# Final combine: one tile per group of the weighted expert rows moved from the vector engine to the scalar and GpSimd engines

A Trainium2 kernel in raw Bass, reviewed for correctness before it was run.

## The reference

~~~python
import numpy as np
import jax
import jax.numpy as jnp
def _softmax(x, axis=-1):
    return jax.nn.softmax(x, axis=axis)
def _gelu(x):
    return jax.nn.gelu(x, approximate=True)
def _silu(x):
    return jax.nn.silu(x)
def _sigmoid(x):
    return jax.nn.sigmoid(x)
def _layernorm(x, axis=-1, eps=1e-05):
    m = jnp.mean(x, axis=axis, keepdims=True)
    v = jnp.var(x, axis=axis, keepdims=True)
    return (x - m) / jnp.sqrt(v + eps)
def _scatter_add(tgt, idx, src, axis=0):
    return tgt.at[idx].add(src)
def _segment_sum(src, seg, n):
    return jax.ops.segment_sum(src, seg, n)
kernel_name = 'mk_macaron_d1_jaxref_r4_67c260'
def setup_inputs(seed: int=0):
    np.random.seed(seed)
    _w = jnp.asarray
    def _L0_attn_setup():
        import jax, jax.numpy as jnp
        import numpy as np
        B, S, D, DI = (2, 1024, 256, 1024)
        def _gelu(x):
            return jax.nn.gelu(x, approximate=False)
        def _ln(x, g, b, eps=1e-05):
            mu = jnp.mean(x, axis=-1, keepdims=True)
            var = jnp.mean((x - mu) ** 2, axis=-1, keepdims=True)
            return (x - mu) / jnp.sqrt(var + eps) * g + b
        def _mlp(x, w1, b1, w2, b2):
            return _gelu(x @ w1 + b1) @ w2 + b2
        key = jax.random.key(seed)
        ks = jax.random.split(key, 16)
        s = 0.02
        def W(k, shape):
            return jax.random.normal(k, shape, dtype=jnp.float32) * s
        return {'x': jax.random.normal(ks[0], (B, S, D), dtype=jnp.float32), 'ln_g': jnp.ones((D,), jnp.float32), 'ln_b': jnp.zeros((D,), jnp.float32), 'h1_w1': W(ks[1], (D, DI)), 'h1_b1': jnp.zeros((DI,), jnp.float32), 'h1_w2': W(ks[2], (DI, D)), 'h1_b2': jnp.zeros((D,), jnp.float32), 'h2_w1': W(ks[3], (D, DI)), 'h2_b1': jnp.zeros((DI,), jnp.float32), 'h2_w2': W(ks[4], (DI, D)), 'h2_b2': jnp.zeros((D,), jnp.float32), 'fm_w1': W(ks[5], (D, DI)), 'fm_b1': jnp.zeros((DI,), jnp.float32), 'fm_w2': W(ks[6], (DI, D)), 'fm_b2': jnp.zeros((D,), jnp.float32)}
    _L0_attn_in = _L0_attn_setup()
    def _L0_ffn_setup():
        import jax, jax.numpy as jnp
        import numpy as np
        H = 256
        I = 128
        E = 64
        K = 2
        EPS = 1e-06
        CAP = 256
        def _rmsnorm(x, w, eps=EPS):
            v = jnp.mean(x.astype(jnp.float32) ** 2, axis=-1, keepdims=True)
            return (x.astype(jnp.float32) * jax.lax.rsqrt(v + eps)).astype(x.dtype) * w
        key = jax.random.key(seed)
        ks = jax.random.split(key, 8)
        B, S = (2, 1024)
        s_h = 1.0 / np.sqrt(H)
        s_i = 1.0 / np.sqrt(I)
        return {'hidden_states': jax.random.normal(ks[0], (B, S, H), jnp.float32), 'rms_w': jnp.ones((H,), jnp.float32), 'gate_w': jax.random.normal(ks[1], (E, H), jnp.float32) * s_h, 'w13': jax.random.normal(ks[2], (E, H, 2 * I), jnp.float32) * s_h, 'w2': jax.random.normal(ks[3], (E, I, H), jnp.float32) * s_i, 'sw_gate': jax.random.normal(ks[4], (H, I), jnp.float32) * s_h, 'sw_up': jax.random.normal(ks[5], (H, I), jnp.float32) * s_h, 'sw_down': jax.random.normal(ks[6], (I, H), jnp.float32) * s_i}
    _L0_ffn_in = _L0_ffn_setup()
    _d = {'L0_attn_x': _L0_attn_in['x'], 'L0_attn_ln_g': _L0_attn_in['ln_g'], 'L0_attn_ln_b': _L0_attn_in['ln_b'], 'L0_attn_h1_w1': _L0_attn_in['h1_w1'], 'L0_attn_h1_b1': _L0_attn_in['h1_b1'], 'L0_attn_h1_w2': _L0_attn_in['h1_w2'], 'L0_attn_h1_b2': _L0_attn_in['h1_b2'], 'L0_attn_h2_w1': _L0_attn_in['h2_w1'], 'L0_attn_h2_b1': _L0_attn_in['h2_b1'], 'L0_attn_h2_w2': _L0_attn_in['h2_w2'], 'L0_attn_h2_b2': _L0_attn_in['h2_b2'], 'L0_attn_fm_w1': _L0_attn_in['fm_w1'], 'L0_attn_fm_b1': _L0_attn_in['fm_b1'], 'L0_attn_fm_w2': _L0_attn_in['fm_w2'], 'L0_attn_fm_b2': _L0_attn_in['fm_b2'], 'L0_ffn_rms_w': _L0_ffn_in['rms_w'], 'L0_ffn_gate_w': _L0_ffn_in['gate_w'], 'L0_ffn_w13': _L0_ffn_in['w13'], 'L0_ffn_w2': _L0_ffn_in['w2'], 'L0_ffn_sw_gate': _L0_ffn_in['sw_gate'], 'L0_ffn_sw_up': _L0_ffn_in['sw_up'], 'L0_ffn_sw_down': _L0_ffn_in['sw_down']}
    _x0 = _d['L0_attn_x']
    _d['L0_attn_x'] = jax.random.normal(jax.random.fold_in(jax.random.key(seed), 1), (8, 1024, 256), dtype=_x0.dtype)
    del _x0
    return _d
def reference(L0_attn_x, L0_attn_ln_g, L0_attn_ln_b, L0_attn_h1_w1, L0_attn_h1_b1, L0_attn_h1_w2, L0_attn_h1_b2, L0_attn_h2_w1, L0_attn_h2_b1, L0_attn_h2_w2, L0_attn_h2_b2, L0_attn_fm_w1, L0_attn_fm_b1, L0_attn_fm_w2, L0_attn_fm_b2, L0_ffn_rms_w, L0_ffn_gate_w, L0_ffn_w13, L0_ffn_w2, L0_ffn_sw_gate, L0_ffn_sw_up, L0_ffn_sw_down):
    def _L0_attn_ref(x, ln_g, ln_b, h1_w1, h1_b1, h1_w2, h1_b2, h2_w1, h2_b1, h2_w2, h2_b2, fm_w1, fm_b1, fm_w2, fm_b2):
        import jax, jax.numpy as jnp
        import numpy as np
        B, S, D, DI = (2, 1024, 256, 1024)
        def _gelu(x):
            return jax.nn.gelu(x, approximate=False)
        def _ln(x, g, b, eps=1e-05):
            mu = jnp.mean(x, axis=-1, keepdims=True)
            var = jnp.mean((x - mu) ** 2, axis=-1, keepdims=True)
            return (x - mu) / jnp.sqrt(var + eps) * g + b
        def _mlp(x, w1, b1, w2, b2):
            return _gelu(x @ w1 + b1) @ w2 + b2
        n = _ln(x, ln_g, ln_b)
        W1 = _mlp(n, h1_w1, h1_b1, h1_w2, h1_b2)
        W2 = _mlp(n, h2_w1, h2_b1, h2_w2, h2_b2)
        W3 = jnp.einsum('bzn,bsn->bzs', W1, W2)
        W3 = jnp.tril(W3)
        t = jnp.einsum('bzs,bsm->bzm', W3, n)
        t = _ln(_gelu(t), ln_g, ln_b)
        x1 = x + t
        out = x + _mlp(_ln(x1, ln_g, ln_b), fm_w1, fm_b1, fm_w2, fm_b2)
        return out
    def _L0_ffn_ref(hidden_states, rms_w, gate_w, w13, w2, sw_gate, sw_up, sw_down):
        import jax, jax.numpy as jnp
        import numpy as np
        H = 256
        I = 128
        E = 64
        K = 2
        EPS = 1e-06
        CAP = 256
        def _rmsnorm(x, w, eps=EPS):
            v = jnp.mean(x.astype(jnp.float32) ** 2, axis=-1, keepdims=True)
            return (x.astype(jnp.float32) * jax.lax.rsqrt(v + eps)).astype(x.dtype) * w
        B, S, Hh = hidden_states.shape
        residual = hidden_states
        x = _rmsnorm(hidden_states, rms_w).reshape(-1, Hh)
        T = x.shape[0]
        logits = x.astype(jnp.float32) @ gate_w.astype(jnp.float32).T
        probs = jax.nn.softmax(logits, axis=-1)
        topk_w, topk_ids = jax.lax.top_k(probs, K)
        topk_w = (topk_w / jnp.sum(topk_w, axis=-1, keepdims=True)).astype(x.dtype)
        flat_e = topk_ids.reshape(-1)
        order = jnp.argsort(flat_e)
        se = flat_e[order]
        tok = order // K
        counts = jax.ops.segment_sum(jnp.ones_like(se, jnp.int32), se, num_segments=E)
        starts = jnp.cumsum(counts) - counts
        pos = jnp.arange(se.shape[0]) - starts[se]
        pos_c = jnp.minimum(pos, CAP)
        buf = jnp.zeros((E, CAP + 1, Hh), x.dtype).at[se, pos_c].set(x[tok])
        xb = buf[:, :CAP]
        gu = jnp.einsum('ech,ehf->ecf', xb, w13)
        g, u = jnp.split(gu, 2, axis=-1)
        hact = jax.nn.silu(g) * u
        yb = jnp.einsum('eci,eih->ech', hact, w2)
        yb = jnp.concatenate([yb, jnp.zeros((E, 1, Hh), yb.dtype)], axis=1)
        y_slot = yb[se, pos_c]
        w_slot = topk_w.reshape(-1)[order]
        moe_out = jnp.zeros((T, Hh), x.dtype).at[tok].add(w_slot[:, None] * y_slot)
        shared = jax.nn.silu(x @ sw_gate) * (x @ sw_up) @ sw_down
        out = (moe_out + shared).reshape(B, S, Hh) + residual
        return out
    x = L0_attn_x
    x = x + 0.5 * _L0_ffn_ref(_layernorm(x, axis=-1), L0_ffn_rms_w, L0_ffn_gate_w, L0_ffn_w13, L0_ffn_w2, L0_ffn_sw_gate, L0_ffn_sw_up, L0_ffn_sw_down)
    x = x + _L0_attn_ref(_layernorm(x, axis=-1), L0_attn_ln_g, L0_attn_ln_b, L0_attn_h1_w1, L0_attn_h1_b1, L0_attn_h1_w2, L0_attn_h1_b2, L0_attn_h2_w1, L0_attn_h2_b1, L0_attn_h2_w2, L0_attn_h2_b2, L0_attn_fm_w1, L0_attn_fm_b1, L0_attn_fm_w2, L0_attn_fm_b2)
    x = x + 0.5 * _L0_ffn_ref(_layernorm(x, axis=-1), L0_ffn_rms_w, L0_ffn_gate_w, L0_ffn_w13, L0_ffn_w2, L0_ffn_sw_gate, L0_ffn_sw_up, L0_ffn_sw_down)
    return x
_drawn_inputs = setup_inputs
def setup_inputs(seed=0):
    import zlib
    import numpy as np
    out = dict(_drawn_inputs(seed))
    spreads = {'L0_attn_ln_g': (1.0, 0.2),
     'L0_attn_ln_b': (0.0, 0.1),
     'L0_attn_h1_b1': (0.0, 0.542),
     'L0_attn_h1_b2': (0.0, 0.348),
     'L0_attn_h2_b1': (0.0, 0.504),
     'L0_attn_h2_b2': (0.0, 0.296),
     'L0_attn_fm_b1': (0.0, 0.408),
     'L0_attn_fm_b2': (0.0, 0.1),
     'L0_ffn_rms_w': (1.0, 0.2)}
    factors = {}
    for name, (base, spread) in spreads.items():
        noise = np.random.default_rng([zlib.crc32(name.encode()), seed]).standard_normal(out[name].shape)
        drawn = base * np.exp(spread * noise) if base else spread * noise
        out[name] = jnp.asarray(drawn.astype(out[name].dtype))
    for name, factor in factors.items():
        out[name] = (out[name] * factor).astype(out[name].dtype)
    return out
~~~

## The kernel before

This version passed the check below.

Parts that the change does not touch are left out, as marked.

~~~python
from contextlib import ExitStack
import concourse.bass as bass
import numpy as np
from concourse import mybir
fp32 = mybir.dt.float32
bf16 = mybir.dt.bfloat16
u32 = mybir.dt.uint32
ALU = mybir.AluOpType
ACT = mybir.ActivationFunctionType
AX = mybir.AxisListType
ds = bass.ds
P = 128
D = 256
KD = D // P
SEQS, SEQ = 8, 1024
TOKENS = SEQS * SEQ
TILES = TOKENS // P
GT = 4
GROUPS = TILES // GT
GW = GT * P
EXPERTS, INNER, CAP = 64, 128, 256
CH = CAP // P
SLOTS = EXPERTS * CAP
LN_EPS, RMS_EPS = 1e-5, 1e-6
class Count:
# ... lines 26 to 37 left out
    def settle(self):
        self.eng.wait_ge(self.sem, self.first + self.n)
    def settle_alone(self):
        hold(self.eng, self.sem, self.first + self.n, self.passed)
# ... lines 42 to 44 left out
def keep_turning(pe, out, zeros, times):
    for _ in range(times):
        pe.matmul(out, zeros[:, 0:P], zeros[:, :], start=True, stop=True)
def rows(ap, g, tiles=GT):
    v = ap.rearrange("(g t p) n -> g p t n", t=tiles, p=P)
    return v[ds(g, 1), :, :, :].rearrange("a p t n -> p (a t) n")
class Semaphores:
# ... lines 52 to 54 left out
    def take(self, gathers, late):
# ... lines 56 to 60 left out
        if gathers:
            self.made += 1
            return self.outer.enter_context(self.nc.semaphore(f"gathers{self.made}"))
        if self.free:
            handle = self.free.pop()
        else:
            self.made += 1
            handle = self.outer.enter_context(self.nc.semaphore(f"signal{self.made}"))
# ... lines 69 to 83 left out
class Kit:
    def __init__(self, nc, ctx, outer, tag):
        self.nc, self.ctx, self.outer, self.tag = nc, ctx, outer, tag
    def sb(self, name, shape, dt=fp32):
        return self.ctx.enter_context(self.nc.sbuf_tensor(f"{self.tag}_{name}", shape, dt))
    def ps(self, name, shape, dt=fp32):
        return self.ctx.enter_context(self.nc.psum_tensor(f"{self.tag}_{name}", shape, dt))
    def sem(self, name, gathers=False, late=False):
        return self.outer.take(gathers, late)
class Early:
    N, GATHERED = 4, 2
    def __init__(self, nc, kit, w):
        self.w, at = w, nc.sbuf_top - 5 * 4096
        def tiles(name, shape):
            nonlocal at
            out = []
# ... lines 100 to 110 left out
def dispatch(nc, outer, tag, consts, routing, x, w, xn_d, base_d, home, early):
    RX, RN, RB, F = 6, 4, 5, 2
    with ExitStack() as ctx:
# ... lines 114 to 263 left out
        def _(act):
            def normalise(g):
# ... lines 266 to 269 left out
                for t in range(GT):
                    act.activation(base[g % RB][:, t, :], x_in[g % RX][:, t, :], ACT.Identity, bias=shift[s][:, 0, t:t + 1], scale=c[s][:, t:t + 1]).then_inc(based, 1)
                if g >= RN:
                    act.wait_ge(xn_stored[g % RN], 16 * (g // RN))
# ... lines 274 to 289 left out
            def tokens(g):
                s = g % F
                act.wait_ge(chosen_done, g + 1)
                if g >= F:
                    act.wait_ge(lists_added, g - F + 1)
                act.activation(token_of[s][:, :, :, 0, :], chosen[s][:, :, :, :], ACT.Copy, scale=consts["partition"][:, 0:1]).then_inc(token_ready, 1)
                for t in range(GT):
                    last = act.activation(token_of[s][:, :, t, 1, :], chosen[s][:, :, t, :], ACT.Copy, scale=float(g * GT + t))
                last.then_inc(token_ready, 1)
            normalise(0)
            act.wait_ge(gate_turned, 1)
            act.activation(gate[:, :, :], ps_t[0][:, 0:KD * EXPERTS].rearrange("p (k e) -> p k e", k=KD), ACT.Copy).then_inc(gate_ready, 1)
            normalise(1)
            copy_turned(0)
# ... lines 304 to 495 left out
def experts(nc, outer, tag, consts, routing, w, xn_d, y_d, home, early):
    R, F, X = 4, 2, 3
    fr = mybir.dt.float32r
    with ExitStack() as ctx:
# ... lines 500 to 561 left out
        def _(act):
            def round_weights(e):
# ... lines 564 to 567 left out
                if e >= F:
                    act.wait_ge(gate_up_ready, e - F + 1)
                act.activation(w13_hi[e % F][:, :, :], w13[e % R][:, :, :], ACT.Copy).then_inc(w_rounded, 1)
            def round_rows(e):
                act.wait_ge(turned, e + 1)
                if e >= X:
                    act.wait_ge(gate_up_ready, e - X + 1)
                act.activation(x_hi[e % X][:, :, :], ps_t[e % F][:, :, :], ACT.Copy).then_inc(x_rounded, 1)
            def gate(e):
                act.wait_ge(gate_up_ready, e + 1)
# ... lines 578 to 580 left out
            def copy_y(e):
                act.wait_ge(y_ready, e + 1)
                if e >= R:
                    act.wait_ge(y_stored[e % R], 16 * (e // R))
                act.activation(y[e % R][:, :, :], ps_y[e % F][:, :, :], ACT.Copy).then_inc(y_copied, 1)
            round_weights(0)
            round_rows(0)
# ... lines 588 to 684 left out
class Home:
    ROOM = 2048
# ... lines 687 to 696 left out
    def load(self, sp):
# ... lines 698 to 707 left out
        for row, name in ((self.g_row, "ln_g"), (self.b_row, "ln_b"), (self.b2_row, "fm_b2")):
            sp.dma_start(row[:, :], w[name].partition_broadcast(P)).then_inc(self.b_loaded, 16)
    def make_weights(self):
        fr = mybir.dt.float32r
        self.weights_at = -(-self.kit.nc.sbuf_base // 32) * 32
        self.w1 = [[self.kit.sb(f"w1_{m}_{part}", [P, KD, 1024], fr) for part in "hl"] for m in range(3)]
        self.w2 = [[self.kit.sb(f"w2_{m}_{part}", [P, 1024 // P, D], fr) for part in "hl"] for m in range(3)]
    def part(self, n, p):
        return (self.w1, self.w2)[n % 2][n // 2][p][:, :, :].rearrange("p a b -> p (a b)")
    def round(self, act, n):
        act.wait_ge(self.loaded[n], 16)
        act.activation(self.part(n, 0), self.room[:, n, :], ACT.Copy).then_inc(self.rounded, 1)
    def subtract(self, dve, n):
        dve.wait_ge(self.rounded, n + 1)
        dve.tensor_tensor(self.part(n, 1), self.room[:, n, :], self.part(n, 0).bitcast(fp32), ALU.subtract).then_inc(self.split, 1)
def attention_to_end(nc, outer, tag, consts, routing, home, w, base_d, y_d, base1_d, xs_d, meta_d, y2_d, out):
    fr = mybir.dt.float32r
    FC = 1024 // P
    RING, GELUS, PARTS, LAG = 3, 2, 3, 2
    H1, H2, FM = range(3)
    PER = 3 * FC
    HALVES = GROUPS
    XR = 4
    CB = GT // 2
    CW = CB * P
# ... lines 733 to 766 left out
    with ExitStack() as ctx:
# ... lines 768 to 810 left out
        work = [ps(f"work{s}", [P, GW]) for s in range(2)]
        def split_up(flat, first, count, size, form, **sizes):
            return [flat[:, first + s * size:first + (s + 1) * size].rearrange(form, **sizes) for s in range(count)]
        def flat(tile, form):
            return tile[:, :, :].rearrange(form)
        WR, YR, OR, EF, EX = 8, 8, 8, 2, 3
# ... lines 817 to 833 left out
            return nc.alloc_sbuf_tensor_at(f"final_{name}", shape, fp32, offset=at[0] - size)
        FR, FY, FF, FE, FS = 13, 4, 2, 4, 4
        sw_gate, sw_up, sw_down = over("sw_gate", [P, KD, INNER]), over("sw_up", [P, KD, INNER]), over("sw_down", [P, D])
        total = [over(f"total{s}", [P, GT, D]) for s in range(6)]
        halves = over("halves", [P, 2, TILES])
        f_scale, f_shift, f_work, f_odds = [over(name, [P, TILES]) for name in ("scale", "shift", "work", "odds")]
        total += [over("total6", [P, GT, D]), over("total7", [P, GT, D]), xn, t_rows]
        total = [tile[:, :, :] for tile in total + [w2_rows] + over_hid]
        y_rows = [over(f"y_rows{s}", [P, 2, GT, D]) for s in range(FY)]
        xg += [y_rows[2][:, s // 2, CH * (s % 2):CH * (s % 2 + 1), :] for s in range(4)]
        y += [y_rows[3][:, s // 2, CH * (s % 2):CH * (s % 2 + 1), :] for s in range(4)]
        xf = [over(f"xf{s}", [P, GT, D]) for s in range(FF)]
        xf_t = [over(f"xf_t{s}", [P, KD, GW]) for s in range(FF)]
        f_silu, f_hidden = [[over(f"{name}{s}", [P, GW]) for s in range(FF)] for name in ("silu", "hidden")]
        f_gate, f_up = [ring[0], ring[2]], [ring[1], acc[0]]
        f_down = [bank[:, :].rearrange("p (t d) -> p t d", t=2) for bank in (acc[1], acc[2])]
        def slot(g):
            return (g if g < FE else g - FE) % FF
        def f_turned_in(g):
            return acc[1:3] if g == 1 else work
        def over_by(g):
            if g < FE:
                return max(0, g - FF + 1)
            return FE if g < FE + FF else g - FF + 1
        def xn_of(h):
            return xn[:, :, :] if h < HALVES - 1 else xn_last
        def x1_of(j):
            return x1[:, j % XR, :, :]
        def total_of(g):
            return total[g % FR] if g < HALVES - 2 else x1_of(g)
        def z_of(j):
            return zn[:, j % 2, 0, :, :]
        def n_of(j):
            return zn[:, j % 2, 1, :, :]
        def state_of(j, chunk):
            return state[(2 * (j % 2) + chunk) % 2]
        base_loaded = [sem(f"base_loaded{s}") for s in range(XR)]
# ... lines 871 to 886 left out
        sw_loaded, total_loaded = sem("sw_loaded"), [sem(f"total_loaded{s}") for s in range(10)]
        y_rows_loaded, out_stored = [sem(f"y_rows_loaded{s}") for s in range(FY)], [sem(f"out_stored{s}") for s in range(FS)]
        odds_ready, f_step, f_scaled, halved = sem("odds_ready", late=True), sem("f_step", late=True), sem("f_scaled", late=True), sem("halved", late=True)
        last_weighed = sem("last_weighed", late=True)
# ... lines 891 to 918 left out
        def _(sp):
            FILLS = 16
            SPAN = SLOTS // FILLS // P
# ... lines 922 to 953 left out
                sp.dma_start(xg[e % YR], rows_of[e, :, :, :]).then_inc(slots_loaded[e % YR], 16)
            for j in range(HALVES):
                if 2 <= j:
                    store(j - 2)
                    if j + 2 < HALVES:
                        load_base(j + 2)
                if 2 <= j < 2 + FILLS // 2:
                    for n in range(2):
                        fill_zeros(y2_d[0:2 * TOKENS, :], 2 * (j - 2) + n, y2_zeroed)
            sp.wait_ge(added, 8 * HALVES)
            sp.wait_ge(t_step, 16 * (HALVES - 2) + 8)
            sp.wait_ge(x_stored[(HALVES - 4) % XR], 16 * (HALVES // XR))
            sp.wait_ge(x_stored[(HALVES - 3) % XR], 16 * (HALVES // XR))
            def load_total(g):
                if g >= FR:
                    sp.wait_ge(out_stored[(g - FR) % FS], 16 * ((g - FR) // FS + 1))
                sp.dma_start(total_of(g), rows(base1_d, g)).then_inc(total_landed(g)[0], 16)
            def store_out(g):
                sp.wait_ge(f_added, GT * (g + 1))
                sp.wait_ge(f_shared, 2 * (g + 1))
                if g >= FS:
                    sp.wait_ge(out_stored[g % FS], 16 * (g // FS))
                sp.dma_start(rows(out, g), total_of(g)).then_inc(out_stored[g % FS], 16)
            for e in range(WR):
                load_w13(e)
                load_w2(e)
            sp.wait_ge(hid_used, item(HALVES - 1, 2 * FC - 1) + 1)
            sp.wait_ge(x_stored[2], 16 * 3)
            for g in range(FE):
                load_total(g)
            sp.dma_start(sw_gate[:, :, :], w["sw_gate"].rearrange("(k p) n -> p k n", p=P)).then_inc(sw_loaded, 16)
            sp.dma_start(sw_up[:, :, :], w["sw_up"].rearrange("(k p) n -> p k n", p=P)).then_inc(sw_loaded, 16)
            sp.dma_start(sw_down[:, :], w["sw_down"]).then_inc(sw_loaded, 16)
            for h in (HALVES - 2, HALVES - 1):
                sp.wait_ge(*scattered(xs_scattered, h))
            for e in range(YR):
                load_slots(e)
            sp.wait_ge(y2_zeroed, 16 * FILLS)
            def load_y_rows(g):
                if g >= FY:
                    sp.wait_ge(f_added, GT * (g - FY + 1))
                for k in range(2):
                    sp.dma_start(y_rows[g % FY][:, k, :, :], rows(y2_d[k * TOKENS:(k + 1) * TOKENS, :], g)).then_inc(y_rows_loaded[g % FY], 16)
            for e in range(YR, EXPERTS + 3):
                if e < EXPERTS:
                    load_slots(e)
                    load_w13(e)
                if WR <= e - 3:
                    load_w2(e - 3)
                if e == YR + 1:
                    for h in (HALVES - 2, HALVES - 1):
                        sp.wait_ge(*scattered(meta_scattered, h))
                    sp.dma_start(who, meta_d[0:SLOTS, :].rearrange("(p e c) a -> p e (c a)", p=P, c=CH)).then_inc(who_loaded, 16)
                if e == EXPERTS - 18:
                    for h in range(HALVES - 2 - XR, HALVES - 2):
                        sp.wait_ge(x_stored[h % XR], 16 * (h // XR + 1))
                    sp.wait_ge(hid_used, item(HALVES, FC - 1) + 1)
                    load_total(FE)
                    load_total(FE + 1)
# ... lines 1013 to 1018 left out
            for g in range(GROUPS):
                if g >= FY:
                    store_out(g - FY)
                load_y_rows(g)
                if g > FY and g + FR - FY - 1 < HALVES - 2:
                    load_total(g + FR - FY - 1)
            for g in range(GROUPS - FY, GROUPS):
                store_out(g)
            for s in range(FS):
                sp.wait_ge(out_stored[s], 16 * len(range(s, GROUPS, FS)))
        @block.gpsimd
        def _(pool):
# ... lines 1031 to 1062 left out
            def counts(h):
                pool.wait_ge(either_ready, h + 1)
                pool.wait_ge(counted, 4 * h)
                for t in range(GT):
# ... lines 1067 to 1070 left out
                    pool.tensor_tensor(dst, src, either[:, t, :], ALU.add).then_inc(counted, 1)
            def scatter_rows(h, first=0, last=2 * GT):
                pool.wait_ge(slots_ready, 4 * (h + 1))
                if h < HALVES - 1:
                    pool.wait_ge(weighed, h + 1)
                else:
                    pool.wait_ge(last_weighed, GT)
                if h == 0:
                    pool.wait_ge(xs_zeroed, 16 * 16)
                for n in range(first, last):
# ... lines 1081 to 1084 left out
                    ).then_inc(xs_scattered[h % 2], 16)
            def scatter_meta(h, first=0, last=2 * GT):
                if h == 0:
                    pool.wait_ge(meta_filled, 16)
# ... lines 1089 to 1094 left out
            def sums(j):
# ... lines 1096 to 1098 left out
                for t in range(GT):
                    pool.tensor_tensor(xs[:, t, :], xs[:, t, :], zs[:, t, :], ALU.add).then_inc(sums_done, 1)
                pool.wait_ge(sums_done, 12 * j + 4)
                for t in range(GT):
                    pool.tensor_tensor(zs[:, t, :], zs[:, t, :], b_row[:, :], ALU.add).then_inc(sums_done, 1)
                for t in range(GT):
                    pool.tensor_tensor(xs[:, t, :], xs[:, t, :], b2_row[:, :], ALU.add).then_inc(sums_done, 1)
            def mask(j):
                for c in range(2):
# ... lines 1108 to 1149 left out
            counts(last - 1)
            scatter_rows(last - 1, 0, 4)
            out_roots(last)
            scatter_rows(last - 1, 4, 8)
            scatter_meta(last - 1, 0, 7)
            scatter_rows(last)
            scatter_meta(last - 1, 7, 8)
            scatter_meta(last)
            pool.wait_ge(who_loaded, 16)
            for e in range(EXPERTS):
                pool.wait_ge(y_copied, e + 1)
                for c in range(CH):
                    pool.indirect_dma_start(
                        out=y2_d, out_offset=bass.IndirectOffsetOnAxis(ap=who[:, e, c:c + 1], axis=0),
                        in_=y[e % OR][:, c, :], in_offset=None,
                    ).then_inc(y_stored[e % OR], 16)
            for s in range(OR):
                pool.wait_ge(y_stored[s], 16 * CH * (EXPERTS // OR))
        @block.scalar
        def _(act):
            act.activation(table_in[:, :], consts["partition"][:, :], ACT.Gelu)
            def turned_hi(j, what, dst, ready):
                for k in range(KD):
                    act.wait_ge(work_full[k], work_use(k, j, what) + 1)
                    act.activation(dst[0][:, k, :], work[k][:, :], ACT.Copy).then_inc(ready, 1)
            def chunk(j, pos):
                m, c, n = (pos // FC if j < HALVES else FM), pos % FC, item(j, pos)
                act.wait_ge(ring_full, n + 1)
                if n >= PARTS:
                    act.wait_ge(hid_used, n - PARTS + 1)
                act.activation(hid[n % PARTS][0][:, :], ring[n % RING][:, :], ACT.Gelu, bias=b1[:, m, c:c + 1])
                if n >= GELUS:
                    act.wait_ge(hid_ready, n - GELUS + 1)
                act.activation(gelu[n % GELUS][:, :], ring[n % RING][:, :], ACT.Gelu, bias=b1[:, m, c:c + 1]).then_inc(ring_free, 1)
            def normalise(h):
                now = slice(h * GT, (h + 1) * GT)
                a, b = affine[:, 1, now], affine[:, 2, now]
# ... lines 1187 to 1189 left out
                for t in range(GT):
                    act.activation(xn_of(h)[:, t, :], x1_of(h)[:, t, :], ACT.Identity, bias=b[:, t:t + 1], scale=a[:, t:t + 1]).then_inc(normed, 1)
            def base_rows(h):
                now = slice(h * GT, (h + 1) * GT)
                c, d = affine[:, 3, now], affine[:, 4, now]
                act.wait_ge(normed, GT * (h + 1))
                for t in range(GT):
                    xs = x1_of(h)[:, t, :]
                    act.activation(xs, xs, ACT.Identity, bias=d[:, t:t + 1], scale=c[:, t:t + 1]).then_inc(based, 1)
            def copy_turned(j):
                for k in range(KD):
                    act.wait_ge(work_full[k], work_use(k, j, TURN_X) + 1)
                    act.activation(xn_t[:, k, :], work[k][:, :], ACT.Copy).then_inc(x_turned, 1)
            def copy_scores(j):
                if j >= 2:
                    act.wait_ge(place_ready, j - 1)
                for c in range(2):
                    act.wait_ge(work_full[c], work_use(c, j, SCORES) + 1)
                    act.activation(scores[:, c, :], work[c][:, 0:CW + P], ACT.Copy).then_inc(scores_out, 1)
            def gelu_t(j):
                for c in range(2):
# ... lines 1211 to 1237 left out
            def f_normalise(g, t):
# ... lines 1239 to 1243 left out
                i = g * GT + t
                act.activation(xf[slot(g)][:, t, :], total_of(g)[:, t, :], ACT.Identity, bias=f_shift[:, i:i + 1], scale=f_scale[:, i:i + 1]).then_inc(f_normed, 1)
            def f_copy_turned(g):
                if over_by(g):
                    act.wait_ge(f_gate_up_ready, over_by(g))
                for k in range(KD):
                    act.wait_ge(f_turned, g + 1)
                    act.activation(xf_t[slot(g)][:, k, :], f_turned_in(g)[k][:, :], ACT.Copy).then_inc(xf_t_ready, 1)
            def f_silu_of(g):
                act.wait_ge(f_gate_up_ready, g + 1)
# ... lines 1254 to 1256 left out
            def weigh_shared(wt):
                for k in range(KD):
                    act.activation(wt[:, k, :], wt[:, k, :], ACT.Copy, scale=home.rms_column[:, k:k + 1]).then_inc(sw_weighed, 1)
            normalise(HALVES - 2)
            turned_hi(HALVES, TURN_M, m_t, m_hi)
# ... lines 1262 to 1274 left out
            def round_weights(e):
                act.wait_ge(w13_loaded[e % WR], 16 * (e // WR + 1))
                if e >= EF:
                    act.wait_ge(gate_up_ready, e - EF + 1)
                act.activation(w13_hi[e % EF], e_w13[e % WR], ACT.Copy).then_inc(we_rounded, 1)
            def round_rows(e):
                act.wait_ge(slots_turned, e + 1)
                if e >= EX:
                    act.wait_ge(gate_up_ready, e - EX + 1)
                act.activation(x_hi[e % EX], ps_t[e % EF], ACT.Copy).then_inc(xe_rounded, 1)
            def gate(e):
                act.wait_ge(gate_up_ready, e + 1)
# ... lines 1287 to 1289 left out
            def copy_y(e):
                act.wait_ge(y_ready, e + 1)
                if e >= OR:
                    act.wait_ge(y_stored[e % OR], 16 * CH * (e // OR))
                act.activation(y[e % OR], ps_y[e % EF], ACT.Copy).then_inc(y_copied, 1)
            round_weights(0)
            round_weights(1)
# ... lines 1297 to 1312 left out
            act.wait_ge(gap_done, HALVES)
            act.activation(f_odds[:, :], gap_all[:, :], ACT.Exp).then_inc(odds_ready, 1)
            f_silu_of(3)
            round_rows(0)
            round_rows(1)
            gate(0)
            round_rows(2)
            round_weights(2)
            for e in range(EXPERTS):
                if e + 3 < EXPERTS:
                    round_rows(e + 3)
                if e:
                    copy_y(e - 1)
                if e + 1 < EXPERTS:
                    gate(e + 1)
                if e + 3 < EXPERTS:
                    round_weights(e + 3)
                n = e - (EXPERTS - 14)
                if 0 <= n < 2 * GT:
                    f_normalise(FE + n // GT, n % GT)
                if e == EXPERTS - 4:
                    f_copy_turned(FE)
                if e == EXPERTS - 1:
                    f_copy_turned(FE + 1)
            copy_y(EXPERTS - 1)
            f_silu_of(FE)
            for t in range(GT):
                f_normalise(FE + 2, t)
            f_silu_of(FE + 1)
            f_copy_turned(FE + 2)
            for t in range(GT):
                f_normalise(FE + 3, t)
            for g in range(FE + 1, GROUPS):
                if g + 2 < GROUPS:
                    f_copy_turned(g + 2)
                if g + 3 < GROUPS:
                    for t in range(GT):
                        f_normalise(g + 3, t)
                if g + 1 < GROUPS:
                    f_silu_of(g + 1)
        @block.vector
        def _(dve):
            def add_first(j):
                x1 = x1_of(j)
                dve.wait_ge(base_loaded[j % XR], 16 * (j // XR + 1))
                dve.wait_ge(rows_loaded, 16 * 2 * GT * j)
                for t in range(GT):
                    dve.scalar_tensor_tensor(x1[:, t, :], ye[:, t, 0, :], routing["halves"][:, j * GT + t, 0:1], x1[:, t, :], ALU.mult, ALU.add).then_inc(added, 1)
            def add_second(j):
                x1 = x1_of(j)
                for t in range(GT):
                    dve.wait_ge(added, 8 * j + t + 1)
                    dve.scalar_tensor_tensor(x1[:, t, :], ye[:, t, 1, :], routing["halves"][:, j * GT + t, 1:2], x1[:, t, :], ALU.mult, ALU.add).then_inc(added, 1)
            def statistics(src, bn, mv, ready, j):
                for t in range(GT):
                    dve.bn_stats(bn[:, t, :], src[:, t, :]).then_inc(ready, 1)
                for t in range(GT):
                    dve.wait_ge(ready, 8 * j + t + 1)
                    dve.bn_aggr(mv[:, t, :], bn[:, t, :]).then_inc(ready, 1)
# ... lines 1372 to 1426 left out
            def slots(h):
# ... lines 1428 to 1435 left out
                dve.wait_ge(place_ready, h + 1)
                dve.tensor_scalar(kept[:, :, :], place[:, :, :], CAP - 1.0, None, ALU.min).then_inc(slot_step, 1)
                dve.tensor_scalar(second[:, :, :], place[:, :, :], float(P), None, ALU.is_ge).then_inc(slot_step, 1)
                dve.wait_ge(slot_step, first + 1)
                dve.scalar_tensor_tensor(late[:, :, :], place[:, :, :], float(CAP), spare_half[:, :, :], ALU.is_ge, ALU.mult).then_inc(slot_step, 1)
                dve.wait_ge(slot_step, first + 3)
                dve.scalar_tensor_tensor(slot_half[:, :, :], expert[:, :, :], float(P), kept[:, :, :], ALU.mult, ALU.add).then_inc(slot_step, 1)
                dve.scalar_tensor_tensor(meta_half[:, :, :], kept[:, :, :], float(SLOTS // P // 2), expert[:, :, :], ALU.mult, ALU.add).then_inc(slot_step, 1)
                dve.wait_ge(slot_step, first + 6)
                dve.scalar_tensor_tensor(slot_half[:, :, :], second[:, :, :], 0.5 - P, slot_half[:, :, :], ALU.mult, ALU.add).then_inc(slot_step, 1)
                dve.wait_ge(slot_step, first + 7)
                dve.scalar_tensor_tensor(meta_half[:, :, :], second[:, :, :], 0.5 - SLOTS / 2, meta_half[:, :, :], ALU.mult, ALU.add).then_inc(slot_step, 1)
                dve.wait_ge(slot_step, first + 8)
                dve.tensor_tensor(slot_half[:, :, :], slot_half[:, :, :], late[:, :, :], ALU.max).then_inc(slots_ready, 1)
                dve.wait_ge(slot_step, first + 9)
                dve.tensor_tensor(meta_half[:, :, :], meta_half[:, :, :], late[:, :, :], ALU.max).then_inc(slots_ready, 1)
                dve.wait_ge(slots_ready, 4 * h + 1)
# ... lines 1453 to 1519 left out
            def add_out(j, at, m):
                dve.wait_ge(sums_done, 12 * (j + 1))
                for k in range(2):
                    e = bank_use(at, m, k)
                    bank_summed(at, m, k)
                    xs = x1_of(j)[:, 2 * k:2 * k + 2, :]
                    dve.tensor_tensor(xs, xs, acc[e % 3][:, :].rearrange("p (t d) -> p t d", t=2), ALU.add).then_inc(acc_free, 1)
            def copy_w2_rows(j):
                for c in range(2 - j % 2):
# ... lines 1529 to 1604 left out
            def first_tile(t):
                rows_x = x1_of(0)[:, t, :]
                dve.wait_ge(first_rows[t], gathered + 16 * 2)
                dve.scalar_tensor_tensor(rows_x, ye[:, t, 0, :], routing["halves"][:, t, 0:1], rows_x, ALU.mult, ALU.add).then_inc(added, 1)
                dve.wait_ge(added, 2 * t + 1)
                dve.scalar_tensor_tensor(rows_x, ye[:, t, 1, :], routing["halves"][:, t, 1:2], rows_x, ALU.mult, ALU.add).then_inc(added, 1)
                dve.wait_ge(added, 2 * t + 2)
                dve.bn_stats(x_bn[:, t, :], rows_x).then_inc(x_stats, 1)
# ... lines 1613 to 1643 left out
            turned_lo(HALVES, TURN_M, m_t, 2 * last, m_hi, m_lo)
            def scale_rows(first, last, steps, scaled):
                now = slice(first * GT, last * GT)
                r1, a, b, c, d = [affine[:, i, now] for i in range(5)]
                dve.wait_ge(o_scaled, 3 * last)
# ... lines 1649 to 1656 left out
            def shares():
                dve.wait_ge(odds_ready, 1)
                dve.tensor_scalar(f_work[:, :], f_odds[:, :], 1.0, None, ALU.add).then_inc(f_step, 1)
                dve.wait_ge(f_step, 5)
                dve.reciprocal(f_work[:, :], f_work[:, :]).then_inc(f_step, 1)
                dve.wait_ge(f_step, 6)
                dve.tensor_scalar(halves[:, 0, :], f_work[:, :], 0.5, None, ALU.mult).then_inc(halved, 1)
                dve.wait_ge(halved, 1)
                dve.tensor_tensor(halves[:, 1, :], halves[:, 0, :], f_odds[:, :], ALU.mult).then_inc(halved, 1)
                dve.wait_ge(halved, 2)
            def f_shared_hidden(g):
                dve.wait_ge(f_silu_ready, g + 1)
                if over_by(g):
                    dve.wait_ge(f_down_ready, over_by(g))
                dve.tensor_tensor(f_hidden[slot(g)][:, :], f_silu[slot(g)][:, :], f_up[slot(g)][:, :], ALU.mult).then_inc(f_hidden_ready, 1)
            def f_add_shared(g, rows_first):
                dve.wait_ge(f_down_ready, g + 1)
                dve.wait_ge(f_normed, GT * (g + 1))
                if rows_first:
                    dve.wait_ge(f_added, GT * (g + 1))
                for k in range(2):
                    half = total_of(g)[:, 2 * k:2 * k + 2, :]
                    dve.scalar_tensor_tensor(half, f_down[k], 0.5, half, ALU.mult, ALU.add).then_inc(f_shared, 1)
            def f_add_rows(g, part, rows_first):
                xs, ys, tiles = total_of(g), y_rows[g % FY], (2 * part, 2 * part + 1)
                dve.wait_ge(y_rows_loaded[g % FY], 2 * 16 * (g // FY + 1))
                if rows_first:
                    dve.wait_ge(f_normed, GT * (g + 1))
                else:
                    dve.wait_ge(f_shared, 2 * g + part + 1)
                for t in tiles:
                    i = g * GT + t
                    dve.scalar_tensor_tensor(xs[:, t, :], ys[:, 0, t, :], halves[:, 0, i:i + 1], xs[:, t, :], ALU.mult, ALU.add).then_inc(f_first, 1)
                for t in tiles:
                    i = g * GT + t
                    dve.wait_ge(f_first, GT * g + t + 1)
                    dve.scalar_tensor_tensor(xs[:, t, :], ys[:, 1, t, :], halves[:, 1, i:i + 1], xs[:, t, :], ALU.mult, ALU.add).then_inc(f_added, 1)
            for c in range(FC):
                rest(HALVES, c)
                if c == 2:
                    scale_rows(0, FE, 0, 0)
                if c == 3:
                    choose(HALVES)
                if c == 4:
                    mark(last - 1)
                if c == 6:
                    places(HALVES)
                    slots(last - 1)
            add_out(last, HALVES, H1)
            out_statistics(last, HALVES, H1)
            def split_weights(e):
                dve.wait_ge(we_rounded, e + 1)
                if e >= EF:
                    dve.wait_ge(gate_up_ready, e - EF + 1)
# ... lines 1711 to 1723 left out
            for t in range(GT):
                dve.wait_ge(normed, GT * last + t + 1)
                dve.tensor_tensor(xn_of(last)[:, t, :], xn_of(last)[:, t, :], rms_w[:, :], ALU.mult).then_inc(last_weighed, 1)
            split_weights(1)
            choose(HALVES + 1)
# ... lines 1729 to 1744 left out
            f_shared_hidden(3)
            f_add_shared(2, rows_first=False)
            f_add_shared(3, rows_first=False)
            split_rows(0)
            split_rows(1)
            gated(0)
            split_rows(2)
            split_weights(2)
            for e in range(EXPERTS):
                if e + 3 < EXPERTS:
                    split_rows(e + 3)
                if e + 1 < EXPERTS:
                    gated(e + 1)
                if e + 3 < EXPERTS:
                    split_weights(e + 3)
                if e == 4:
                    scale_rows(FE, GROUPS, 2, 2)
                    shares()
            halves_due = [2] + [3 if i < 8 else 2 for i in range(GROUPS - FE - 1)]
            assert sum(halves_due) == 2 * GROUPS
            rows_done = 0
            f_shared_hidden(FE)
            for g, due in zip(range(FE, GROUPS), halves_due):
                if g + 1 < GROUPS:
                    f_shared_hidden(g + 1)
                    f_add_shared(g, rows_first=False)
                for n in range(rows_done, rows_done + due):
                    f_add_rows(n // 2, n % 2, rows_first=n // 2 >= GROUPS - 1)
                rows_done += due
            f_add_shared(GROUPS - 1, rows_first=True)
        @block.tensor
        def _(pe):
            TERMS = ((0, 0), (1, 0), (0, 1))
            def turn(src, emptied, count):
                for k in range(KD):
                    if emptied is not None:
                        pe.wait_ge(emptied, count + k + 1)
# ... lines 1782 to 1823 left out
            def turn_x(j, emptied, count):
                if j <= HALVES:
                    pe.wait_ge(weighed, j - 1)
                else:
                    pe.wait_ge(last_weighed, GT)
                for k in range(KD):
                    pe.wait_ge(emptied[k], count[k])
# ... lines 1831 to 1983 left out
            def f_down_of(g):
                pe.wait_ge(f_hidden_ready, g + 1)
                if g:
                    pe.wait_ge(f_shared, 2 * g)
                else:
                    pe.wait_ge(xf_t_ready, KD * 2)
# ... lines 1990 to 2031 left out
            def expert_down(e):
# ... lines 2033 to 2036 left out
                elif e == 0:
                    pe.wait_ge(f_shared, 2 * FE)
                for c in range(CH):
                    last = pe.matmul(ps_y[e % EF][:, c, :], e_hidden[e % EF][:, c * P:(c + 1) * P], e_w2[e % WR], start=True, stop=True)
# ... lines 2041 to 2099 left out
def build(nc, x, w, aw, out):
    with ExitStack() as outer, ExitStack() as ctx:
        xn_d = nc.dram_tensor("xn_rows", (TOKENS, D), fp32, kind="Internal").ap()
        base_d = nc.dram_tensor("base_rows", (TOKENS, D), fp32, kind="Internal").ap()
        y_d = nc.dram_tensor("expert_rows", (SLOTS + 1, D), fp32, kind="Internal").ap()
# ... lines 2105 to 2115 left out
        with ExitStack() as held:
# ... lines 2117 to 2125 left out
            base1_d = nc.dram_tensor("base1_rows", (TOKENS, D), fp32, kind="Internal").ap()
            xs_d = nc.dram_tensor("slot_rows", (SLOTS + 2 * TOKENS, D), fp32, kind="Internal").ap()
            meta_d = nc.dram_tensor("slot_ids", (SLOTS + 2 * TOKENS, 1), u32, kind="Internal").ap()
            y2_d = nc.dram_tensor("token_rows", (2 * TOKENS + SLOTS, D), fp32, kind="Internal").ap()
            attention_to_end(nc, signals, "attention", consts, routing, home, w, base_d, y_d, base1_d, xs_d, meta_d, y2_d, out_rows)
_FFN = ["rms_w", "gate_w", "w13", "w2", "sw_gate", "sw_up", "sw_down"]
_ATTN = ["x", "ln_g", "ln_b"] + [f"{m}_{p}" for m in ("h1", "h2", "fm") for p in ("w1", "b1", "w2", "b2")]
def kernel(**inputs):
# ... lines 2134 to 2137 left out
    def declare(prefix, names):
        aps = {}
        for name in names:
            a = np.ascontiguousarray(inputs[prefix + name])
            arrays[f"in_{prefix}{name}"] = a
            aps[name] = nc.dram_tensor(f"in_{prefix}{name}", a.shape, mybir.dt.from_np(a.dtype), kind="ExternalInput").ap()
        return aps
    aw, w = declare("L0_attn_", _ATTN), declare("L0_ffn_", _FFN)
    out = nc.dram_tensor("out", (SEQS, SEQ, D), fp32, kind="ExternalOutput").ap()
# ... lines 2147 to 2150 left out
~~~

## The change

The tail of the last feed-forward layer is bound by the vector engine, which adds two weighted expert rows into each of four tiles per group. The change takes the fourth tile of every group but the last off that engine. The scalar engine scales that tile's two rows in place by `halves`, and GpSimd adds them together and then into the total. The existing semaphores `odds_ready` and `last_weighed` are carried on for the new hand-offs, and the store and reload waits are recounted.

~~~diff
--- before.py
+++ after.py
@@ -848,8 +848,13 @@
         f_gate, f_up = [ring[0], ring[2]], [ring[1], acc[0]]
         f_down = [bank[:, :].rearrange("p (t d) -> p t d", t=2) for bank in (acc[1], acc[2])]
         def slot(g):
             return (g if g < FE else g - FE) % FF
+        halves_due = [2] + [3 if i < 8 else 2 for i in range(GROUPS - FE - 1)]
+        def groups_by(n):
+            return min(sum(halves_due[:n]) // 2, GROUPS - 1)
+        def tiles_added(g):
+            return (GT - 1) * (g + 1) + (g == GROUPS - 1)
         def f_turned_in(g):
             return acc[1:3] if g == 1 else work
         def over_by(g):
             if g < FE:
@@ -968,9 +973,11 @@
                 if g >= FR:
                     sp.wait_ge(out_stored[(g - FR) % FS], 16 * ((g - FR) // FS + 1))
                 sp.dma_start(total_of(g), rows(base1_d, g)).then_inc(total_landed(g)[0], 16)
             def store_out(g):
-                sp.wait_ge(f_added, GT * (g + 1))
+                sp.wait_ge(f_added, tiles_added(g))
+                if g < GROUPS - 1:
+                    sp.wait_ge(last_weighed, GT + 2 * (g + 1))
                 sp.wait_ge(f_shared, 2 * (g + 1))
                 if g >= FS:
                     sp.wait_ge(out_stored[g % FS], 16 * (g // FS))
                 sp.dma_start(rows(out, g), total_of(g)).then_inc(out_stored[g % FS], 16)
@@ -990,9 +997,10 @@
                 load_slots(e)
             sp.wait_ge(y2_zeroed, 16 * FILLS)
             def load_y_rows(g):
                 if g >= FY:
-                    sp.wait_ge(f_added, GT * (g - FY + 1))
+                    sp.wait_ge(f_added, tiles_added(g - FY))
+                    sp.wait_ge(last_weighed, GT + 2 * (g - FY + 1))
                 for k in range(2):
                     sp.dma_start(y_rows[g % FY][:, k, :, :], rows(y2_d[k * TOKENS:(k + 1) * TOKENS, :], g)).then_inc(y_rows_loaded[g % FY], 16)
             for e in range(YR, EXPERTS + 3):
                 if e < EXPERTS:
@@ -1164,8 +1172,16 @@
                         in_=y[e % OR][:, c, :], in_offset=None,
                     ).then_inc(y_stored[e % OR], 16)
             for s in range(OR):
                 pool.wait_ge(y_stored[s], 16 * CH * (EXPERTS // OR))
+            for g in range(GROUPS - 1):
+                t = GT - 1
+                first, second, row = y_rows[g % FY][:, 0, t, :], y_rows[g % FY][:, 1, t, :], total_of(g)[:, t, :]
+                pool.wait_ge(odds_ready, 1 + 2 * (g + 1))
+                pool.tensor_tensor(first, first, second, ALU.add).then_inc(last_weighed, 1)
+                pool.wait_ge(last_weighed, GT + 2 * g + 1)
+                pool.wait_ge(f_shared, 2 * (g + 1))
+                pool.tensor_tensor(row, row, first, ALU.add).then_inc(last_weighed, 1)
         @block.scalar
         def _(act):
             act.activation(table_in[:, :], consts["partition"][:, :], ACT.Gelu)
             def turned_hi(j, what, dst, ready):
@@ -1333,8 +1349,15 @@
                 if e == EXPERTS - 4:
                     f_copy_turned(FE)
                 if e == EXPERTS - 1:
                     f_copy_turned(FE + 1)
+            def weigh_rows(first, last):
+                for g in range(first, last):
+                    t, i = GT - 1, g * GT + GT - 1
+                    act.wait_ge(halved, 2)
+                    act.wait_ge(y_rows_loaded[g % FY], 2 * 16 * (g // FY + 1))
+                    for k in range(2):
+                        act.activation(y_rows[g % FY][:, k, t, :], y_rows[g % FY][:, k, t, :], ACT.Copy, scale=halves[:, k, i:i + 1]).then_inc(odds_ready, 1)
             copy_y(EXPERTS - 1)
             f_silu_of(FE)
             for t in range(GT):
                 f_normalise(FE + 2, t)
@@ -1349,8 +1372,9 @@
                     for t in range(GT):
                         f_normalise(g + 3, t)
                 if g + 1 < GROUPS:
                     f_silu_of(g + 1)
+                weigh_rows(groups_by(g - FE), groups_by(g - FE + 1))
         @block.vector
         def _(dve):
             def add_first(j):
                 x1 = x1_of(j)
@@ -1672,14 +1696,14 @@
             def f_add_shared(g, rows_first):
                 dve.wait_ge(f_down_ready, g + 1)
                 dve.wait_ge(f_normed, GT * (g + 1))
                 if rows_first:
-                    dve.wait_ge(f_added, GT * (g + 1))
+                    dve.wait_ge(f_added, tiles_added(g))
                 for k in range(2):
                     half = total_of(g)[:, 2 * k:2 * k + 2, :]
                     dve.scalar_tensor_tensor(half, f_down[k], 0.5, half, ALU.mult, ALU.add).then_inc(f_shared, 1)
             def f_add_rows(g, part, rows_first):
-                xs, ys, tiles = total_of(g), y_rows[g % FY], (2 * part, 2 * part + 1)
+                xs, ys, tiles = total_of(g), y_rows[g % FY], (2 * part, 2 * part + 1) if part == 0 or g == GROUPS - 1 else (2 * part,)
                 dve.wait_ge(y_rows_loaded[g % FY], 2 * 16 * (g // FY + 1))
                 if rows_first:
                     dve.wait_ge(f_normed, GT * (g + 1))
                 else:
@@ -1688,9 +1712,9 @@
                     i = g * GT + t
                     dve.scalar_tensor_tensor(xs[:, t, :], ys[:, 0, t, :], halves[:, 0, i:i + 1], xs[:, t, :], ALU.mult, ALU.add).then_inc(f_first, 1)
                 for t in tiles:
                     i = g * GT + t
-                    dve.wait_ge(f_first, GT * g + t + 1)
+                    dve.wait_ge(f_first, (GT - 1) * g + t + 1)
                     dve.scalar_tensor_tensor(xs[:, t, :], ys[:, 1, t, :], halves[:, 1, i:i + 1], xs[:, t, :], ALU.mult, ALU.add).then_inc(f_added, 1)
             for c in range(FC):
                 rest(HALVES, c)
                 if c == 2:
@@ -1759,9 +1783,8 @@
                     split_weights(e + 3)
                 if e == 4:
                     scale_rows(FE, GROUPS, 2, 2)
                     shares()
-            halves_due = [2] + [3 if i < 8 else 2 for i in range(GROUPS - FE - 1)]
             assert sum(halves_due) == 2 * GROUPS
             rows_done = 0
             f_shared_hidden(FE)
             for g, due in zip(range(FE, GROUPS), halves_due):
~~~

## The check

The check is the build for the chip, then a run in the instruction-level simulator with its race detector on. The run must end, and the outputs must be finite and agree with the reference within bounds. The ways it can end:

A. it passes
B. a data race: two accesses to the same memory (SBUF, PSUM or DRAM) that nothing orders, a PSUM bank conflict among them
C. a semaphore race: a wait that different increments can meet, or an increment or clear that is not ordered with a wait and can change what the wait sees
D. deadlock or hang: instructions wait on each other for ever, whether the build finds the cycle, the simulator stops, or the run times out
E. NaN or inf turns up in an output or on the way
F. wrong values: finite, but they differ from the reference by more than the check allows
G. a read of memory that was never written or still holds another tile's data, or an access out of bounds
H. the build refuses the kernel: no space, an operand or instruction that the hardware rules do not allow, or a check of the builder such as low-precision accumulation
I. the chip stops the program with an error

## The review, before the run

Constants: GROUPS = 16, GT = 4, FE = 4, FY = 4. `halves_due` is [2], then eight 3s, then three 2s, which sums to 32. `groups_by(0..12)` is therefore 0, 1, 2, 4, 5, 7, 8, 10, 11, 13, 14, 15, 15.

**Coverage of `weigh_rows` (least trusted).** The only call is `weigh_rows(groups_by(g - FE), groups_by(g - FE + 1))`, inside `for g in range(FE + 1, GROUPS)`.
- The first trip has g = 5 and calls `weigh_rows(1, 2)`. The last, g = 15, calls `weigh_rows(15, 15)`, which is empty.
- The trips cover groups 1 to 14. Group 0 would need `weigh_rows(0, groups_by(1))` before the loop, beside `f_silu_of(FE + 1)`. The vector loop starts at FE and does use `halves_due[0]`.

**`odds_ready`.** The Exp adds 1 and fourteen groups add 2 each, so it ends at 29. GpSimd waits for `1 + 2 * (g + 1)`, which is 3 for group 0 and 31 for group 14. There are two consequences.
1. For group 0, the value 3 is reached by the weighing of group 1. GpSimd then runs `pool.tensor_tensor(first, first, second, ALU.add)` on `y_rows[0]`.
   - The scalar engine has by then waited only on `y_rows_loaded[1]`, never on `y_rows_loaded[0]`.
   - The Trainium skill's DMA page says two DMAs on one queue are not ordered in completion, so group 1 landing may prove nothing about group 0.
   - The vector engine waits on `y_rows_loaded[0]` in `f_add_rows(0, 0)`. Its next hand-off towards the scalar engine is `f_shared_hidden(6)`, which itself needs `f_silu_of(6)`. The scalar engine passes that point and reaches `weigh_rows(1, 2)` with no wait on later vector work.
   - GpSimd's own `f_shared` wait comes after the first add, and value 2 predates the load anyway.
   - So the DMA write of `y_rows[0][:, :, 3, :]` and GpSimd's read and write of it are likely unordered. The rows are also unweighted, which would be a wrong value.
2. For group 14, 31 is never reached. GpSimd stops, `store_out(14)` waits for `last_weighed` = 34, and the run cannot end.

The likely race lies at GpSimd's first new instruction, well before the hang at its fifteenth group. A detector that works on ordering and raises as it goes reports the race first. One that credits queue order, or reports only at the end, would leave the hang as the first failure. The code elsewhere waits on every slot's semaphore separately, for example `for s in range(OR)`, which suggests queue order earns no credit.

**Checked and found safe**
- `f_added`: three per group and four for group 15, a total of 49; `tiles_added(15)` = 48 + 1.
- `f_first`: the base is 3g. Tiles 0, 1, 2 wait for 3g+1 to 3g+3, and group 15 goes to 49.
- `last_weighed`: the vector engine gives 4, then GpSimd 2 per group. The older waits for GT precede the first GpSimd increment through `f_silu_of(6)` and the PE work before it.
- Reuse of `odds_ready`: `shares()` waits for 1, and the scalar engine waits for `halved` = 2 before adding more.
- Reload of `y_rows`: `load_y_rows(g)` waits for `tiles_added(g - FY)` and for `GT + 2 * (g - FY + 1)`, so all three compute engines have finished with the old rows.
- The total's fourth tile: GpSimd waits for `f_shared` at 2(g+1) before its second add. The vector engine then touches only tiles 0 to 2, and the store waits for both engines.
- GpSimd's two adds are separated by its own wait on `last_weighed`, as they need to be.
- Operands are fp32 in SBUF with equal shapes; `halves[:, k, i:i + 1]` is a legal per-partition scale; Copy is already used throughout. No PSUM operand reaches GpSimd.
- No early cycle: weighing g+4 needs GpSimd's group g, which needs weighing g+1.

Chances: A 1%, B 53%, C 2%, D 40%, E 0.5%, F 2%, G 1%, H 0.5%, I 0%.

Forecast: B

## The result

The version deadlocked.

~~~text
DeadlockException: Deadlock detected!
simulate(): machine quiescent with 6 timeline(s) still parked — deadlock:
  core 0 I-28767: parked on SemWait { wait: SyncWait { sync_type: semaphore, id: 97, ant_name: Some("barrier_Pool_Activation_PE_DVE_SP_release"), wait_mode: sem_ge_imm, wait_value: Some(1), wait_reg: None }, receive_overhead_ns: 4 }
  core 0 I-28769: parked on SemWait { wait: SyncWait { sync_type: semaphore, id: 97, ant_name: Some("barrier_Pool_Activation_PE_DVE_SP_release"), wait_mode: sem_ge_imm, wait_value: Some(1), wait_reg: None }, receive_overhead_ns: 12 }
  core 0 I-28771: parked on SemWait { wait: SyncWait { sync_type: semaphore, id: 97, ant_name: Some("barrier_Pool_Activation_PE_DVE_SP_release"), wait_mode: sem_ge_imm, wait_value: Some(1), wait_reg: None }, receive_overhead_ns: 11 }
  core 0 I-7481: parked on SemWait { wait: SyncWait { sync_type: semaphore, id: 172, ant_name: Some("signal73"), wait_mode: sem_ge_imm, wait_value: Some(34), wait_reg: None }, receive_overhead_ns: 0 }
  core 0 I-9923: parked on SemWait { wait: SyncWait { sync_type: semaphore, id: 176, ant_name: Some("signal77"), wait_mode: sem_ge_imm, wait_value: Some(31), wait_reg: None }, receive_overhead_ns: 35 }
  core 0 I-9925: parked on DeviceAcquire { device: Engine { engine: Pool, component: WAIT_STAGE }, role: OTHER, parts: DeviceParts { mask: 65535, mode: 0 } }
  Core 0: PL is stuck at I-9923 (TensorTensor, kernel.py:1180): signal77 (Sem176) is 29 and must be >= 31. Everything found on this core that adds to it has run; SP I-3345 (DMACopy, kernel.py:532) is the last in program order.
  Core 0: ACT is stuck at I-28767 (EventSemaphore, just after kernel.py:1359): barrier_Pool_Activation_PE_DVE_SP_release (Sem97) is 0 and must be >= 1. PL I-28776 (EventSemaphore) would add 4, but comes 6 instructions after I-9923, where PL is stuck.
  Core 0: SP is stuck at I-7481 (EventSemaphore, just before kernel.py:983): signal73 (Sem172) is 32 and must be >= 34. PL I-9923 (TensorTensor, kernel.py:1180) would add 1, but PL is stuck at it; 1 more instruction would add to it.
  Core 0: DVE is stuck at I-28771 (EventSemaphore, just after kernel.py:1703): barrier_Pool_Activation_PE_DVE_SP_release (Sem97) is 0 and must be >= 1. PL I-28776 (EventSemaphore) would add 4, but comes 6 instructions after I-9923, where PL is stuck.
  Core 0: PE is stuck at I-28769 (EventSemaphore, just after kernel.py:2014): barrier_Pool_Activation_PE_DVE_SP_release (Sem97) is 0 and must be >= 1. PL I-28776 (EventSemaphore) would add 4, but comes 6 instructions after I-9923, where PL is stuck.
~~~

## The repair

A later version passed the same check. Against the failing version:

~~~diff
--- before.py
+++ after.py
@@ -1359,18 +1359,19 @@
                         act.activation(y_rows[g % FY][:, k, t, :], y_rows[g % FY][:, k, t, :], ACT.Copy, scale=halves[:, k, i:i + 1]).then_inc(odds_ready, 1)
             copy_y(EXPERTS - 1)
             f_silu_of(FE)
             for t in range(GT):
                 f_normalise(FE + 2, t)
             f_silu_of(FE + 1)
             f_copy_turned(FE + 2)
             for t in range(GT):
                 f_normalise(FE + 3, t)
+            weigh_rows(0, groups_by(1))
             for g in range(FE + 1, GROUPS):
                 if g + 2 < GROUPS:
                     f_copy_turned(g + 2)
                 if g + 3 < GROUPS:
                     for t in range(GT):
                         f_normalise(g + 3, t)
                 if g + 1 < GROUPS:
                     f_silu_of(g + 1)
                 weigh_rows(groups_by(g - FE), groups_by(g - FE + 1))
~~~

## Why

The fault is a missing call. The change's helper `weigh_rows` issues two scalings on the scalar engine for each group it is given, each ending in `.then_inc(odds_ready, 1)`. The only call of the helper in the failing version is `weigh_rows(groups_by(g - FE), groups_by(g - FE + 1))`, inside `for g in range(FE + 1, GROUPS)`.

With FE = 4 the first trip, g = 5, calls `weigh_rows(1, 2)`. `groups_by(0)` is 0 and `groups_by(1)` is 1, so the span from 0 to 1 is never asked for. The trip g = 14 calls `weigh_rows(14, 15)`, and the trip g = 15 calls `weigh_rows(15, 15)`, which is empty. Groups 1 to 14 are weighed and group 0 is not. The vector loop runs over `range(FE, GROUPS)` and uses `halves_due[0]`; the scalar loop starts one trip later.

**Counts.** `odds_ready` gets 1 from the Exp and 2 from each of fourteen groups: 1 + 28 = 29. GpSimd waits with `pool.wait_ge(odds_ready, 1 + 2 * (g + 1))`, which is 31 for g = 14. The tool says "signal77 (Sem176) is 29 and must be >= 31", at line 1180, the first new add. Every earlier wait is met one group late: g = 0 needs 3, which the weighing of group 1 supplies, and so on to g = 13.

**Who stands where.** In code order come `store_out` on SP, the GpSimd loop, then `weigh_rows` on the scalar engine.
- The scalar engine has finished its program and stands at the barrier just after line 1359.
- GpSimd waits for increments that no instruction still holds: "Everything found on this core that adds to it has run". This is a missing producer, not a cycle.
- SP waits for `last_weighed` at 34, which is `GT + 2 * (g + 1)` at g = 14, so in `store_out(14)`. It reads 32 = 4 + 2 × 14, the groups 0 to 13 that GpSimd finished. SP still needs two increments: one from the stuck GpSimd add and one from the add that follows it.
- The vector and tensor engines, like the scalar engine, are at the barrier that GpSimd would release.

The tool also names "SP I-3345 (DMACopy, kernel.py:532)". Line 532 lies in `experts`, and semaphore handles are taken again by later stages, so this is most likely an earlier user of the same handle.

**The repair.** It is one line, `weigh_rows(0, groups_by(1))`, placed before the loop. It calls `weigh_rows(0, 1)`. The total becomes 31, and the wait of group g is now met exactly when groups 0 to g are weighed.

This cures rather than silences. Without it GpSimd adds group 0's two rows unscaled by `halves`, so the fourth tile of group 0 would be wrong; the failing run did not get as far as a comparison (not run). The line also makes the scalar engine wait on `y_rows_loaded[0]` before GpSimd touches those rows. Lowering GpSimd's wait by two would end the hang but keep the unscaled rows (not run). No line of the repair is unrelated.

**Not settled.** The printed output has no race report. It does not show whether the detector credits the order of two loads issued by SP, whether left-out lines order group 0's load before GpSimd's add, or whether a race would have been reported later.

## On a chip

It would hang on a chip too: GpSimd would wait for a count that no instruction can supply, and the Trainium skill's page "Debugging Trainium Hangs" lists unsatisfiable semaphore waits among the causes of hangs. The code also shows that group 0's fourth tile would be combined without its weights before the hang.

## The review in hindsight

The review found the cause and worked out the hang in full: group 0 left out of `weigh_rows`, `odds_ready` ending at 29, group 14 needing 31, and `store_out(14)` needing 34. Those are the numbers in the tool's message. It nevertheless chose B.

The step that went wrong is "A detector that works on ordering and raises as it goes reports the race first", supported by "The code elsewhere waits on every slot's semaphore separately, for example `for s in range(OR)`, which suggests queue order earns no credit." Two things were assumed there: how the detector treats two loads issued by SP, and when it reports.

The quoted loop is GpSimd's closing wait on `y_stored`, for indirect stores on another queue. A closing wait on every slot fits a detector that credits queue order as well as one that does not. The DMA page cited describes the chip, not the detector. Left-out lines could also hold an order that the review could not see.

The hang needed no assumption about the detector. Adding up the printed increments and comparing them with the largest wait shows it, so it deserved more weight than a race that depended on an unstated rule.

## What to carry to other kernels

When work moves to another engine in loops scheduled by a shared table, list the spans each loop asks for and check that they join from the first item to the last; a loop that starts one trip later than its partner drops the first span unless a call outside the loop covers it. Add up all increments of each semaphore and compare the total with the largest wait. When a producer skips the first item, its consumer may not hang until the last one, because each earlier wait can be met by the next item's increments; the first item is then used without the producer's work.
